# A change to a kernel

A Trainium2 kernel in Tile for eight cores. Each change is traced through the code before it is run; then its result is given, and at the end why.

## The inputs

From the reference program:

~~~python
kernel_name = 'mk_macaron_d2_jaxref_r8_9ac717'
~~~

The reference program's inputs, by name, type and shape, before any split over the cores:

~~~text
L0_attn_x: bfloat16 [1, 2048, 128]
L0_attn_Wq: bfloat16 [128, 128]
L0_attn_bq: bfloat16 [128]
L0_attn_Wk: bfloat16 [128, 128]
L0_attn_bk: bfloat16 [128]
L0_attn_Wv: bfloat16 [128, 128]
L0_attn_bv: bfloat16 [128]
L0_attn_Wo: bfloat16 [128, 128]
L0_attn_bo: bfloat16 [128]
L0_attn_qk_scale: bfloat16 [1, 1, 1, 1]
L0_ffn_gate_W: bfloat16 [8, 128]
L0_ffn_expert_W: bfloat16 [8, 128, 128]
L0_ffn_out_W: bfloat16 [128, 128]
L1_attn_Wqkv: bfloat16 [384, 128]
L1_attn_bqkv: bfloat16 [384]
L1_attn_Wout: bfloat16 [128, 128]
L1_attn_bout: bfloat16 [128]
L1_ffn_group_centroids: bfloat16 [8, 128]
L1_ffn_expert_centroids: bfloat16 [32, 128]
L1_ffn_bias: bfloat16 [32]
L1_ffn_wg: bfloat16 [32, 128, 256]
L1_ffn_wu: bfloat16 [32, 128, 256]
L1_ffn_wd: bfloat16 [32, 256, 128]
L1_ffn_sg: bfloat16 [128, 256]
L1_ffn_su: bfloat16 [128, 256]
L1_ffn_sd: bfloat16 [256, 128]
~~~

## The kernel

This version passes the check below.

~~~python
import contextlib
import ml_dtypes
import numpy as np
from concourse import bass, mybir
F32 = mybir.dt.float32
BF = mybir.dt.bfloat16
ACT = mybir.ActivationFunctionType
ALU = mybir.AluOpType
AX = mybir.AxisListType
CORES = [list(range(8))]
CAP = 320.0
SAFE = 60.0
KV = 286
NT = 4
NU = 8
def input_shard_spec():
    return {}
def _consts():
    p = np.arange(128)
    ident = np.eye(128, dtype=np.float32)
    tri = (p[:, None] < p[None, :]).astype(np.float32)
    hm = np.stack([p // 8 == j for j in (0, 1, 2, 3, 8, 9, 10, 11)] + [(p // 8) % 8 == j for j in (4, 5, 6, 7)], 1).astype(np.float32)
    cb = np.concatenate([ident, tri, np.ones((128, 128), np.float32), hm], 1)
    inv = (1.0 / 10000.0 ** (np.arange(0, 8, 2, dtype=np.float32) / np.float32(8))).astype(np.float32)
    per = np.zeros((8, 128, 32), np.float32)
    d = np.arange(8)
    sign = np.where(d < 4, -1.0, 1.0).astype(np.float32)
    for r in range(8):
        for h in range(2):
            pos = (h * 1024 + r * 128 + p).astype(np.float32)
            fr = pos[:, None] * inv[d % 4][None, :]
            per[r, :, h * 8:h * 8 + 8] = np.cos(fr)
            per[r, :, 16 + h * 8:24 + h * 8] = np.sin(fr) * sign[None, :]
    low = (np.arange(8)[None, :] < np.arange(8)[:, None]).astype(np.float32)
    low = np.repeat(low[:, None, :, None], 128, 3)
    return cb, per, low
def kernel(tc, ins, outs):
    nc = tc.nc
    V, S, G, T = nc.vector, nc.scalar, nc.gpsimd, nc.tensor
    pid = nc.sync.partition_id()
    cb_np, per_np, low_np = _consts()
    cb_d = nc.inline_tensor(cb_np.astype(ml_dtypes.bfloat16), name="cb_const")
    per_d = nc.inline_tensor(per_np, name="per_const")
    low_d = nc.inline_tensor(low_np.astype(ml_dtypes.bfloat16), name="low_const")
    with contextlib.ExitStack() as es:
        cp = es.enter_context(tc.sbuf_pool(name="cp", bufs=1))
        wk = es.enter_context(tc.sbuf_pool(name="wk", bufs=2))
        ptp = es.enter_context(tc.sbuf_pool(name="ptp", bufs=6))
        qd = es.enter_context(tc.sbuf_pool(name="qd", bufs=4))
        sp = es.enter_context(tc.psum_pool(name="sp", bufs=2))
        op = es.enter_context(tc.psum_pool(name="op", bufs=1))
        gp = es.enter_context(tc.psum_pool(name="gp", bufs=2))
        yp = es.enter_context(tc.psum_pool(name="yp", bufs=1))
        def ct(shape, dt, name):
            return cp.tile(shape, dt, name=name, tag=name)
        def wt(shape, dt, name):
            return wk.tile(shape, dt, name=name, tag=name)
        ctag = ["g"]
        act_free = [True]
        evac2 = [True]
        def pt_(shape, dt, name):
            if ctag[0] == "g":
                return gp.tile(shape, dt, name=name, tag="g")
            return sps_(shape, dt, name) if ctag[0] == "sps" else oacc_(shape, dt, name)
        def oacc_(shape, dt, name):
            t = op.tile([128, 1024 if dt == BF else 512], dt, name=name, tag="oacc")
            return view(t, shape)
        def sps_(shape, dt, name):
            t = sp.tile([128, 2048 if dt == BF else 1024], dt, name=name, tag="sps")
            return view(t, shape)
        def view(t, shape):
            n = int(np.prod(shape[1:]))
            v = t[0:shape[0], 0:n]
            if len(shape) == 3:
                v = v.rearrange("p (a b) -> p a b", b=shape[2])
            elif len(shape) == 4:
                v = v.rearrange("p (a b c) -> p a b c", b=shape[2], c=shape[3])
            elif len(shape) == 5:
                v = v.rearrange("p (a b c d) -> p a b c d", b=shape[2], c=shape[3], d=shape[4])
            return v
        xin = ct([128, 2, 128], BF, "xin")
        nc.sync.dma_start(out=xin[:], in_=ins["L0_attn_x"].rearrange("b (h r p) d -> r p (b h) d", h=2, p=128)[bass.ds(pid, 1)].rearrange("r p h d -> (r p) h d"))
        cbt = ct([128, 396], BF, "cbt")
        S.dma_start(out=cbt[:], in_=cb_d[:, :])
        identb, tri, onesb, hmaskb = cbt[:, 0:128], cbt[:, 128:256], cbt[:, 256:384], cbt[:, 384:396]
        gw = ct([8, 128], BF, "gw")
        S.dma_start(out=gw[:], in_=ins["L0_ffn_gate_W"][:, :])
        ow = ct([128, 128], BF, "ow")
        S.dma_start(out=ow[:], in_=ins["L0_ffn_out_W"][:, :])
        ew = ct([128, 2, 128], BF, "ew")
        S.dma_start(out=ew[:], in_=ins["L0_ffn_expert_W"][0:2, :, :].rearrange("e h d -> h e d"))
        wqkv0 = ct([128, 3, 128], BF, "wqkv0")
        for i, n in enumerate(["Wq", "Wk", "Wv"]):
            nc.sync.dma_start(out=wqkv0[:, i, :], in_=ins["L0_attn_" + n][:, :])
        brow0 = ct([1, 3, 128], BF, "brow0")
        for i, n in enumerate(["bq", "bk", "bv"]):
            S.dma_start(out=brow0[:, i, :], in_=ins["L0_attn_" + n].rearrange("(o n) -> o n", o=1))
        qsc = ct([1, 1], BF, "qsc")
        nc.sync.dma_start(out=qsc[:], in_=ins["L0_attn_qk_scale"].rearrange("a b c d -> (a b c) d"))
        bo_row = ct([1, 2, 128], BF, "bo_row")
        nc.sync.dma_start(out=bo_row[:, 0, :], in_=ins["L0_attn_bo"].rearrange("(o n) -> o n", o=1))
        nc.sync.dma_start(out=bo_row[:, 1, :], in_=ins["L1_attn_bout"].rearrange("(o n) -> o n", o=1))
        per = ct([128, 32], F32, "per")
        nc.sync.dma_start(out=per[:], in_=per_d[bass.ds(pid, 1), :, :].rearrange("a p f -> (a p) f"))
        low = ct([1, 8, 128], BF, "low")
        nc.sync.dma_start(out=low[:], in_=low_d[bass.ds(pid, 1)].rearrange("a o r f -> (a o) r f"))
        wo0 = ct([128, 128], BF, "wo0")
        nc.sync.dma_start(out=wo0[:], in_=ins["L0_attn_Wo"][:, :])
        cen = ct([40, 128], BF, "cen")
        nc.sync.dma_start(out=cen[0:8, :], in_=ins["L1_ffn_group_centroids"][:, :])
        nc.sync.dma_start(out=cen[8:40, :], in_=ins["L1_ffn_expert_centroids"][:, :])
        eb_row = ct([1, 32], BF, "eb_row")
        nc.sync.dma_start(out=eb_row[:], in_=ins["L1_ffn_bias"].rearrange("(o n) -> o n", o=1))
        w1 = ct([128, 3, 128], BF, "w1")
        nc.sync.dma_start(out=w1[:], in_=ins["L1_attn_Wqkv"].rearrange("(s p) i -> p s i", p=128))
        brow1 = ct([1, 3, 128], BF, "brow1")
        nc.sync.dma_start(out=brow1[:], in_=ins["L1_attn_bqkv"].rearrange("(o s n) -> o s n", o=1, s=3))
        wo1 = ct([128, 128], BF, "wo1")
        nc.sync.dma_start(out=wo1[:], in_=ins["L1_attn_Wout"][:, :])
        sgw = ct([128, 256], BF, "sgw")
        suw = ct([128, 256], BF, "suw")
        sdw = ct([128, 2, 128], BF, "sdw")
        nc.sync.dma_start(out=sgw[:], in_=ins["L1_ffn_sg"][:, :])
        nc.sync.dma_start(out=suw[:], in_=ins["L1_ffn_su"][:, :])
        nc.sync.dma_start(out=sdw[:], in_=ins["L1_ffn_sd"].rearrange("(p c) d -> p c d", c=2))
        wgt = ct([128, 32, 256], BF, "wgt")
        wut = ct([128, 32, 256], BF, "wut")
        wdt = ct([128, 32, 2, 128], BF, "wdt")
        mhalf = ct([128, 1], F32, "mhalf")
        G.memset(mhalf[:], -0.5)
        onesf = ct([1, 128], F32, "onesf")
        G.memset(onesf[:], 1.0)
        xs = [ct([128, 128], F32, "x%d" % h) for h in range(2)]
        identf = ct([128, 128], F32, "identf")
        G.tensor_copy(identf[:], identb)
        kvs = [[ct([128, KV], BF, "kv%d%d" % (l, h)) for h in range(2)] for l in range(2)]
        for l in range(2):
            for h in range(2):
                G.memset(kvs[l][h][:, 128:KV], 1.0)
        gwT = ct([128, 8], F32, "gwT")
        Amat = ct([128, 2, 128], BF, "Amat")
        w1T = ct([128, 3, 128], BF, "w1T")
        wo1T = ct([128, 128], BF, "wo1T")
        cenT = ct([128, 40], F32, "cenT")
        ebb = ct([128, 32], F32, "ebb")
        biasb = [ct([128, 128], F32, "bias%d" % l) for l in range(2)]
        qsb = ct([128, 1], F32, "qsb")
        hmask = ct([128, 12, 128], BF, "hmask")
        cntas = [[ct([1, 8, 33], BF, "cnta%d%d" % (l, h)) for h in range(2)] for l in range(2)]
        kvas = [[ct([128, 8, KV], BF, "kva%d%d" % (l, h)) for h in range(2)] for l in range(2)]
        qms = [[ct([128, 12, 128], BF, "qm%d" % h) for h in range(2)]] * 2
        def layernorm(x, need_f32, need_norm=False, tag="xtb"):
            st = wt([128, 6], F32, "st")
            mv = wt([128, 2], F32, "mv")
            V.bn_stats(st[:], x[:])
            V.bn_aggr(mv[:], st[:])
            rs = wt([128, 1], F32, "rs")
            ve = wt([128, 1], F32, "ve")
            V.tensor_scalar_add(ve[:], mv[:, 1:2], 1e-5)
            G.tensor_tensor(out=rs[:], in0=ve[:], in1=mhalf[:], op=ALU.pow)
            dt = F32 if need_f32 else BF
            xl = wt([128, 128], dt, "xl%d" % need_f32)
            V.tensor_scalar(out=xl[:], in0=x[:], scalar1=mv[:, 0:1], scalar2=rs[:], op0=ALU.subtract, op1=ALU.mult)
            ps = pt_([128, 128], dt, "lnps")
            T.transpose(ps[:], xl[:], identf[:] if need_f32 else identb)
            xtb = wt([128, 128], BF, "%s%d" % (tag, need_f32))
            xtf = rn = None
            if need_f32:
                xtf = wt([128, 128], F32, "xtf")
                V.tensor_copy(xtf[:], ps[:])
                if evac2[0]:
                    S.copy(xtb[:], ps[:])
                else:
                    V.tensor_copy(xtb[:], ps[:])
            else:
                V.tensor_copy(xtb[:], ps[:])
            if need_norm:
                n2 = wt([128, 1], F32, "n2")
                V.tensor_tensor(out=n2[:], in0=rs[:], in1=rs[:], op=ALU.mult)
                V.scalar_tensor_tensor(out=n2[:], in0=mv[:, 1:2], scalar=128.0, in1=n2[:], op0=ALU.mult, op1=ALU.mult)
                rn = wt([128, 1], F32, "rn")
                G.tensor_tensor(out=rn[:], in0=n2[:], in1=mhalf[:], op=ALU.pow)
                V.tensor_scalar_min(rn[:], rn[:], 1e12)
            return xtb, xtf, rn
        def ffn0(h, by_tanh=False):
            x = xs[h]
            xtb, xtf, _ = layernorm(x, True)
            yield
            lg = pt_([128, 8], F32, "lg")
            T.matmul(lg[:], lhsT=xtf[:], rhs=gwT[:], start=True, stop=True)
            o = pt_([128, 2, 128], F32, "ffo")
            T.matmul(o[:], lhsT=xtb[:], rhs=Amat[:], start=True, stop=True)
            mx = wt([128, 1], F32, "mx")
            V.tensor_reduce(out=mx[:], in_=lg[:], axis=AX.X, op=ALU.max, negate=True)
            ex = wt([128, 8], F32, "ex")
            sm = wt([128, 1], F32, "sm")
            if by_tanh:
                V.tensor_scalar_mul(mx[:], mx[:], 0.5)
                S.activation(ex[:], lg[:], ACT.Tanh, bias=mx[:], scale=0.5)
                den = wt([128, 8], F32, "den")
                V.tensor_scalar(out=den[:], in0=ex[:], scalar1=-1.0, scalar2=1.0, op0=ALU.mult, op1=ALU.add)
                V.reciprocal(den[:], den[:])
                V.scalar_tensor_tensor(out=ex[:], in0=ex[:], scalar=1.0, in1=den[:], op0=ALU.add, op1=ALU.mult)
                yield
                V.tensor_reduce(out=sm[:], in_=ex[:], axis=AX.X, op=ALU.add)
            else:
                S.activation(ex[:], lg[:], ACT.Exp, bias=mx[:], accum_out=sm[:])
                yield
            thr = wt([128, 1], F32, "thr")
            V.tensor_scalar_mul(thr[:], sm[:], 0.3)
            V.reciprocal(sm[:], sm[:])
            gt = wt([128, 8], F32, "gt")
            cn = wt([128, 2], F32, "cn")
            V.tensor_scalar(out=gt[:], in0=ex[:], scalar1=thr[:], scalar2=0.0, op0=ALU.is_gt, op1=ALU.add, accum_out=cn[:, 1:2])
            V.tensor_scalar(out=cn[:, 0:1], in0=cn[:, 1:2], scalar1=-1.0, scalar2=8.0, op0=ALU.mult, op1=ALU.add)
            cs = wt([128, 2], F32, "cs")
            V.scalar_tensor_tensor(out=cs[:], in0=ex[:, 0:2], scalar=sm[:], in1=cn[:], op0=ALU.mult, op1=ALU.mult)
            for e in range(2):
                V.scalar_tensor_tensor(out=x[:], in0=o[:, e, :], scalar=cs[:, e:e + 1], in1=x[:], op0=ALU.mult, op1=ALU.add)
            yield
        def qkv(l, h):
            x = xs[h]
            xtb, _, _ = layernorm(x, False)
            yield
            pq = pt_([128, 3, 128], F32, "pq")
            T.matmul(pq[:], lhsT=xtb[:], rhs=(wqkv0 if l == 0 else w1T)[:], start=True, stop=False)
            T.matmul(pq[:], lhsT=onesb[0:1, :], rhs=(brow0 if l == 0 else brow1)[:], start=False, stop=True)
            kv = kvs[l][h]
            qn = wt([128, 2, 128], BF, "qn")
            qk3 = pq[:, 0:2, :].rearrange("p s (h d) -> p (s h) d", d=8)
            qn3 = qn[:].rearrange("p s (h d) -> p (s h) d", d=8)
            if l == 0:
                sq = wt([128, 256], F32, "sq")
                S.activation(sq[:], pq[:, 0:2, :].rearrange("p s d -> p (s d)"), ACT.Square)
                nr = wt([128, 32], F32, "nr")
                V.tensor_reduce(out=nr[:], in_=sq[:].rearrange("p (h d) -> p h d", d=8), axis=AX.X, op=ALU.add)
                S.activation(nr[:], nr[:], ACT.Sqrt)
                V.tensor_scalar_add(nr[:], nr[:], 1e-6)
                V.reciprocal(nr[:], nr[:])
                V.tensor_scalar_mul(nr[:, 0:16], nr[:, 0:16], qsb[:])
                V.tensor_tensor(out=qn3, in0=qk3, in1=nr[:].unsqueeze(2).to_broadcast([128, 32, 8]), op=ALU.mult)
            else:
                t1 = wt([128, 32, 8], F32, "t1")
                V.tensor_tensor(out=t1[:], in0=qk3, in1=per[:, h * 8:h * 8 + 8].unsqueeze(1).to_broadcast([128, 32, 8]), op=ALU.mult)
                t2 = wt([128, 32, 8], F32, "t2")
                for u in range(2):
                    V.tensor_tensor(out=t2[:, :, u * 4:u * 4 + 4], in0=qk3[:, :, (1 - u) * 4:(1 - u) * 4 + 4],
                                    in1=per[:, 16 + h * 8 + u * 4:16 + h * 8 + u * 4 + 4].unsqueeze(1).to_broadcast([128, 32, 4]), op=ALU.mult)
                V.tensor_tensor(out=qn3, in0=t1[:], in1=t2[:], op=ALU.add)
            S.copy(kv[:, 128:272].rearrange("p (k c) -> p k c", c=18)[:, :, 0:16], pq[:, 2, :].rearrange("p (k c) -> p k c", c=16))
            yield
            pT = pt_([128, 2, 128], BF, "qkT")
            T.transpose(pT[:, 1, :], qn[:, 1, :], identb)
            V.tensor_copy(kv[:, 0:128], pT[:, 1, :])
            T.transpose(pT[:, 0, :], qn[:, 0, :], identb)
            qT = wt([128, 128], BF, "qT")
            V.tensor_copy(qT[:], pT[:, 0, :])
            for j in range(0, 12, 6):
                V.tensor_tensor(out=qms[l][h][:, j:j + 6, :], in0=hmask[:, j:j + 6, :], in1=qT[:].unsqueeze(1).to_broadcast([128, 6, 128]), op=ALU.mult)
            yield
            kva = kvas[l][h]
            with tc.collective(replica_groups=CORES, shared_outs=[kva[:]], sems=1) as cc:
                (recv,) = cc.sems
                cc.remote_dma_broadcast_einops(kva[:], kv[:], remote_sem=recv, repeat="R p f -> S p R f")
                cc.wait_inc(recv, 16, acquire=[kva[:]])
            if l == 1:
                V.tensor_tensor(out=x[:], in0=x[:], in1=biasb[l][:], op=ALU.add)
                yield
                q2 = wt([128, 256], F32, "q2")
                qf = qn[:].rearrange("p s d -> p (s d)")
                G.tensor_tensor(out=q2[:], in0=qf, in1=qf, op=ALU.mult)
                n8 = wt([128, 32], F32, "n8")
                V.tensor_reduce(out=n8[:], in_=q2[:].rearrange("p (h d) -> p h d", d=8), axis=AX.X, op=ALU.add)
                nx = wt([128, 1], F32, "nx")
                V.tensor_reduce(out=nx[:], in_=n8[:], axis=AX.X, op=ALU.max)
                V.tensor_scalar(out=nx[:], in0=nx[:], scalar1=float(SAFE * np.sqrt(8.0)), scalar2=None, op0=ALU.is_le)
                V.tensor_tensor(out=nx[:], in0=nx[:], in1=safe0[:], op=ALU.mult)
                V.tensor_scalar(out=risk[h][:], in0=nx[:], scalar1=-1.0, scalar2=1.0, op0=ALU.mult, op1=ALU.add)
            yield
        def row_max(l, qh):
            mm = wt([128, 16, 2], F32, "mm")
            for hd in range(16):
                hb, ip = hd // 8, (hd // 4) % 2
                rows = slice(64 * hb * ip, 64 * hb * ip + (64 if ip else 128))
                lq = qms[l][qh][rows, (8 if ip else 4 * hb) + hd % 4, :]
                for kh in range(2):
                    ps = sps_([128, 8, 128], F32, "smax")
                    for a in range(2):
                        T.matmul(ps[:, 4 * a:4 * a + 4, :], lhsT=lq, rhs=kvas[l][kh][rows, 4 * a:4 * a + 4, 0:128], start=True, stop=True)
                    V.tensor_reduce(out=mm[:, hd, kh:kh + 1], in_=ps[:].rearrange("p a b -> p (a b)"), axis=AX.X, op=ALU.max)
            nmx = wt([128, 16], F32, "nmx")
            V.tensor_reduce(out=nmx[:], in_=mm[:], axis=AX.X, op=ALU.max, negate=True)
            hi = wt([128, 16], BF, "nhi")
            V.tensor_copy(hi[:], nmx[:])
            V.tensor_tensor(out=nmx[:], in0=nmx[:], in1=hi[:], op=ALU.subtract)
            dg = wt([128, 512], BF, "dg")
            V.memset(dg[:], 0.0)
            V.tensor_copy(dg[:, 0:496:33], hi[:])
            V.tensor_copy(dg[:, 16:512:33], nmx[:])
            rows = wt([128, 32, 128], BF, "ye")[0:32, 0:16, :]
            for hd in range(16):
                pm = pt_([32, 128], BF, "pm")
                T.transpose(pm[:], dg[:, hd * 32:hd * 32 + 32], identb)
                V.tensor_copy(rows[:, hd, :], pm[:])
            return rows
        last_av = []
        oaccs = {}
        lastpt = []
        def attn(l, qh, kh, wide):
            scale = 1.0 if l == 0 else float(1.0 / np.sqrt(np.float32(8)))
            if kh == 0:
                oaccs[l, qh] = oacc_([128, 512], F32, "oacc%d%d" % (l, qh))
            oacc = oaccs[l, qh]
            pts = {}
            mrows = row_max(l, qh) if guard[0] else None
            def av(r):
                for jp, i in ([(jp, i) for jp in range(2) for i in (1, 3, 0, 2)] if wide else
                              [(jp, 2 * i2 + i) for i2 in range(2) for jp in range(2) for i in range(2)]):
                        T.matmul(
                            oacc[32 * i:32 * i + 32, jp * 256:(jp + 1) * 256],
                            lhsT=kvas[l][kh][:, r, 128 + 18 * (2 * i + jp):160 + 18 * (2 * i + jp)],
                            rhs=pts[r, i % 2][:, i // 2, jp * 256:(jp + 1) * 256],
                            start=(kh == 0 and r == 0 and jp == 0), stop=(kh == 1 and r == 7),
                            skip_group_check=True,
                        )
            for r in range(8):
                first = (l, qh, kh, r) == (1, 0, 1, 0)
                with tc.manual_schedule(engines={mybir.EngineType.PE}) if first else contextlib.nullcontext():
                  for ip in range(2):
                      st = sps_([128, 2, 512], F32, "st")
                      for a in range(2):
                          T.matmul(
                              st[:, a, :],
                              lhsT=kvas[l][kh][64 * a * ip:64 * a * ip + (64 if ip else 128), r, 0:128],
                              rhs=qms[l][qh][64 * a * ip:64 * a * ip + (64 if ip else 128), 8 if ip else 4 * a:12 if ip else 4 * a + 4, :],
                              start=True, stop=not guard[0],
                          )
                          if guard[0]:
                              T.matmul(st[:, a, :], lhsT=onesb[0:32, :], rhs=mrows[:, 8 * a + 4 * ip:8 * a + 4 * ip + 4, :], start=False, stop=True)
                      pt = ptp.tile([128, 2, 512], BF, name="pt", tag="pt")
                      S.activation(pt[:], st[:], ACT.Exp, scale=scale)
                      pts[r, ip] = pt
                      lastpt[:] = [pt]
                      if ip == 1 and r > 0:
                          av(r - 1)
                      elif ip == 1 and kh == 1:
                          last_av.pop()()
                      if not first:
                          yield
            if kh == 0:
                last_av.append(lambda: av(7))
            else:
                av(7)
        def post(l, h):
            x = xs[h]
            osb = wt([128, 2, 2, 128], F32, "osb")
            of = osb[:].rearrange("p a b c -> p (a b c)")
            V.tensor_copy(of[:], oaccs[l, h][:])
            yield
            ot = (pt_ if ctag[0] == "g" else sps_)([128, 2, 2, 4, 32], F32, "ot")
            for jp in range(2):
                for hf in range(2):
                    T.transpose(ot[:, jp, hf, :, :], osb[:, jp, hf, :], identf[:])
            rc = wt([128, 2, 2, 4], F32, "rc")
            V.reciprocal(rc[:], ot[:, :, :, :, 16])
            at = wt([128, 128], BF, "at")
            av = at[:].rearrange("p (i j f d) -> p f j i d", i=4, j=2, f=2, d=8)
            for hf in range(2):
                V.tensor_tensor(
                    out=av[:, hf], in0=ot[:, :, hf, :, hf * 8:hf * 8 + 8],
                    in1=rc[:, :, hf, :].unsqueeze(3).to_broadcast([128, 2, 4, 8]), op=ALU.mult)
            yield
            pT = pt_([128, 128], BF, "atT_")
            T.transpose(pT[:], at[:], identb)
            atT = wt([128, 128], BF, "atT")
            V.tensor_copy(atT[:], pT[:])
            po = pt_([128, 128], F32, "po")
            T.matmul(po[:], lhsT=atT[:], rhs=(wo0 if l == 0 else wo1T)[:], start=True, stop=True)
            V.tensor_tensor(out=x[:], in0=po[:], in1=x[:], op=ALU.add)
            yield
        lnd, gates, outs_e, combined = {}, {}, {}, {}
        guard = [False]
        risk = [ct([128, 1], F32, "risk%d" % h) for h in range(2)]
        safe0 = ct([128, 1], F32, "safe0")
        for h in range(2):
            G.memset(risk[h][:], 0.0)
        def router(l, h):
            x = xs[h]
            xtb, xtf, rn = layernorm(x, True, True, "xr")
            lnd[l, h] = xtb
            yield
            raw = pt_([128, 40], F32, "raw")
            T.matmul(raw[:], lhsT=xtf[:], rhs=cenT[:], start=True, stop=True)
            g8 = wt([128, 8], F32, "g8")
            V.max(out=g8[:], in_=raw[:, 0:8])
            ms = wt([128, 32], F32, "ms")
            V.scalar_tensor_tensor(out=ms[:], in0=raw[:, 8:40], scalar=rn[:], in1=ebb[:], op0=ALU.mult, op1=ALU.add)
            pen = wt([128, 8], F32, "pen")
            V.tensor_scalar(out=pen[:], in0=raw[:, 0:8], scalar1=g8[:, 3:4], scalar2=-1.0, op0=ALU.is_ge, op1=ALU.add)
            msv = ms[:].rearrange("p (g k) -> p g k", k=4)
            V.scalar_tensor_tensor(out=msv, in0=pen[:].unsqueeze(2).to_broadcast([128, 8, 4]), scalar=1e9, in1=msv, op0=ALU.mult, op1=ALU.add)
            yield
            e8 = wt([128, 8], F32, "e8")
            V.max(out=e8[:], in_=ms[:])
            M = wt([128, 33], BF, "M")
            V.tensor_copy(M[:, 32:33], risk[h][:])
            V.tensor_scalar(out=M[:, 0:32], in0=ms[:], scalar1=e8[:, 3:4], scalar2=None, op0=ALU.is_ge)
            pc = pt_([1, 33], F32, "pc")
            T.matmul(pc[:], lhsT=onesb[:, 0:1], rhs=M[:], start=True, stop=True)
            cnt = wt([1, 33], BF, "cnt")
            V.tensor_copy(cnt[:], pc[:])
            cnta = cntas[l][h]
            with tc.collective(replica_groups=CORES, shared_outs=[cnta[:]], sems=1) as cc:
                (recv,) = cc.sems
                cc.remote_dma_broadcast_einops(cnta[:], cnt[:], remote_sem=recv, repeat="R p f -> S p R f")
                cc.wait_inc(recv, 16, acquire=[cnta[:]])
            yield
            nm = wt([128, 1], F32, "nm")
            V.tensor_scalar_mul(nm[:], e8[:, 0:1], -0.5)
            tt = wt([128, 32], F32, "tt")
            S.activation(tt[:], ms[:], ACT.Tanh, bias=nm[:], scale=0.5)
            td = wt([128, 32], F32, "td")
            V.tensor_scalar(out=td[:], in0=tt[:], scalar1=-1.0, scalar2=1.0, op0=ALU.mult, op1=ALU.add)
            V.reciprocal(td[:], td[:])
            gx = wt([128, 32], F32, "gx")
            V.scalar_tensor_tensor(out=gx[:], in0=tt[:], scalar=1.0, in1=td[:], op0=ALU.add, op1=ALU.mult)
            sm = wt([128, 1], F32, "gsm")
            V.tensor_tensor(out=gx[:], in0=gx[:], in1=M[:, 0:32], op=ALU.mult)
            V.tensor_reduce(out=sm[:], in_=gx[:], axis=AX.X, op=ALU.add)
            V.reciprocal(sm[:], sm[:])
            V.tensor_scalar_mul(gx[:], gx[:], sm[:])
            yield
            pos = pt_([128, 32], F32, "pos")
            T.matmul(pos[:], lhsT=tri, rhs=M[:, 0:32], start=True, stop=False)
            if h == 1:
                for r in range(8):
                    T.matmul(pos[:], lhsT=onesb[0:1, :], rhs=cntas[l][0][:, r, 0:32], start=False, stop=False)
            for r in range(8):
                T.matmul(pos[:], lhsT=low[:, r, :], rhs=cnta[:, r, 0:32], start=False, stop=(r == 7))
            gk = wt([128, 32], F32, "gk")
            V.scalar_tensor_tensor(out=gk[:], in0=pos[:], scalar=CAP, in1=gx[:], op0=ALU.is_lt, op1=ALU.mult)
            dg = ct([128, 32, 128], BF, "dgk")
            for e in range(0, 32, 4):
                G.tensor_tensor(out=dg[:, e:e + 4, :], in0=identb.unsqueeze(1).to_broadcast([128, 4, 128]),
                                in1=gk[:, e:e + 4].unsqueeze(2).to_broadcast([128, 4, 128]), op=ALU.mult)
            gates[l, h] = dg
            yield
        def wg_(e):
            return (sgw[:, :] if e < 0 else wgt[:, e, :]).rearrange("d (p c) -> d c p", c=2)
        def wu_(e):
            return (suw[:, :] if e < 0 else wut[:, e, :]).rearrange("d (p c) -> d c p", c=2)
        moes = {}
        def moe(l, h, ntanh):
            while (l, h) not in lnd:
                yield
            xtb = lnd[l, h]
            ye = wt([128, 32, 128], BF, "ye")
            hsh = wt([128, 1, 2, 128], BF, "hsh")
            pend = []
            cur = [None]
            def flush(keep):
                while len(pend) > keep:
                    e, hs = pend.pop(0)
                    if e % 4 == 0:
                        cur[0] = yp.tile([128, 4, 128], F32, name="yq", tag="yT")
                    for c in range(2):
                        T.matmul(cur[0][:, e % 4, :], lhsT=hs[:, c, :], rhs=wdt[:, e, c, :], start=(c == 0), stop=(c == 1))
                    if e % 4 == 3:
                        (S.copy if act_free[0] and (e < 24 or l == 1 or h == 0) else V.tensor_copy)(ye[:, e - 3:e + 1, :], cur[0][:])
            def upart(es, a_, half):
                n = len(es)
                if not half and 2 * ntanh <= es[0] < 2 * (ntanh + nu):
                    u = up[:, es[0] - 2 * ntanh:es[0] - 2 * ntanh + n]
                else:
                    u = gp.tile([128, 2, 2, 128], F32, name="u", tag="g")
                    for k, e in enumerate(es):
                        for c in range(2):
                            T.matmul(u[:, k, c, :], lhsT=wu_(e)[:, c, :], rhs=xtb[:], start=True, stop=True)
                hs = hsh if es[0] < 0 else ptp.tile([128, 2, 2, 128], BF, name="hs", tag="hs")
                if half:
                    V.scalar_tensor_tensor(out=hs[:, 0:n], in0=a_, scalar=0.5, in1=u[:, 0:n], op0=ALU.mult, op1=ALU.mult)
                else:
                    if False:
                        us = qd.tile([128, 2, 2, 128], BF, name="us", tag="th")
                        S.copy(us[:, 0:n], u[:, 0:n])
                        u = us
                    V.tensor_tensor(out=hs[:, 0:n], in0=a_, in1=u[:, 0:n], op=ALU.mult)
                if es[0] >= 0:
                    for k, e in enumerate(es):
                        pend.append((e, hs[:, k]))
            for p in range(ntanh):
                es = [2 * p, 2 * p + 1]
                g = gp.tile([128, 2, 2, 128], F32, name="g", tag="g")
                for k, e in enumerate(es):
                    for c in range(2):
                        T.matmul(g[:, k, c, :], lhsT=wg_(e)[:, c, :], rhs=xtb[:], start=True, stop=True)
                th = qd.tile([128, 2, 2, 128], BF, name="th", tag="th")
                S.activation(th[:], g[:], ACT.Tanh, scale=0.5)
                a_ = qd.tile([128, 2, 2, 128], BF, name="a_", tag="a_")
                V.scalar_tensor_tensor(out=a_[:], in0=th[:], scalar=1.0, in1=g[:], op0=ALU.add, op1=ALU.mult)
                upart(es, a_[:], True)
                flush(2)
                yield
            moes[l, h] = True
            yield
            up, nu = None, 0
            if h == 0:
                nu = NU
                up = ct([128, 2 * NU, 2, 128], BF, "up")
                for p in range(nu):
                    u = gp.tile([128, 2, 2, 128], F32, name="u", tag="g")
                    for k in range(2):
                        for c in range(2):
                            T.matmul(u[:, k, c, :], lhsT=wu_(2 * (p + ntanh) + k)[:, c, :], rhs=xtb[:], start=True, stop=True)
                    V.tensor_copy(up[:, 2 * p:2 * p + 2], u[:])
                    yield
                moes[l, h, 1] = True
                yield
            rest = list(range(2 * ntanh, 32))
            quads = [rest[i:i + 4] for i in range(0, len(rest), 4)] + [[-1]]
            sgs = {}
            zb = []
            def hold():
                if not zb:
                    z = wt([128, 1], F32, "zb")
                    V.tensor_scalar(out=z[:], in0=lastpt[0][:, 0, 0:1], scalar1=0.0, scalar2=0.0, op0=ALU.is_lt, op1=ALU.mult)
                    zb.append(z)
                return zb[0][:]
            def gpart(q):
                es = quads[q]
                n = len(es)
                g = sps_([128, 4, 2, 128], F32, "gq")
                for k, e in enumerate(es):
                    for c in range(2):
                        T.matmul(g[:, k, c, :], lhsT=wg_(e)[:, c, :], rhs=xtb[:], start=True, stop=True)
                sg = ptp.tile([128, 4, 2, 128], BF, name="sg", tag="sg")
                S.activation(sg[:, 0:n], g[:, 0:n], ACT.Silu, bias=hold())
                sgs[q] = sg
            LA = 2
            for q in range(min(LA, len(quads))):
                gpart(q)
                yield
            for q in range(len(quads)):
                for k in range(0, len(quads[q]), 2):
                    es = quads[q][k:k + 2]
                    upart(es, sgs[q][:, k:k + len(es)], False)
                    flush(2)
                    yield
                if q + LA < len(quads):
                    gpart(q + LA)
            flush(0)
            outs_e[l, h] = (ye, hsh)
            yield
        def combine(l, h):
            while (l, h) not in gates or (l, h) not in outs_e:
                yield
            x = xs[h]
            ye, hsh = outs_e[l, h]
            dg = gates[l, h]
            ya = oacc_([128, 4, 128], F32, "ya") if h == 1 else yp.tile([128, 4, 128], F32, name="ya", tag="yT")
            for c in range(2):
                T.matmul(ya[:, 0, :], lhsT=hsh[:, 0, c, :], rhs=sdw[:, c, :], start=(c == 0), stop=False)
            for e in range(32):
                T.matmul(ya[:, 0, :], lhsT=dg[:, e, :], rhs=ye[:, e, :], start=False, stop=(e == 31))
            V.scalar_tensor_tensor(out=x[:] if l == 0 else obs[h][:], in0=ya[:, 0, :], scalar=0.5, in1=x[:], op0=ALU.mult, op1=ALU.add)
            combined[l, h] = True
            yield
        obs = [ct([128, 128], BF, "ob%d" % h) for h in range(2)]
        oalls = [ct([128, 8, 128], BF, "oall%d" % h) for h in range(2)]
        def out_half(h):
            ob = obs[h]
            oall = oalls[h]
            with tc.collective(replica_groups=CORES, shared_outs=[oall[:]], sems=1) as cc:
                (recv,) = cc.sems
                cc.remote_dma_broadcast_einops(oall[:], ob[:], remote_sem=recv, repeat="R p f -> S p R f")
                cc.wait_inc(recv, 16, acquire=[oall[:]])
            nc.sync.dma_start(
                out=outs[0][0, h * 1024:(h + 1) * 1024, :].rearrange("(r p) d -> p r d", p=128), in_=oall[:])
            yield
        def prep0():
            pw = pt_([128, 128], BF, "pw")
            T.transpose(pw[:], ow[:], identb)
            owT = wt([128, 128], BF, "owT")
            V.tensor_copy(owT[:], pw[:])
            pw = pt_([128, 8], BF, "pwg")
            T.transpose(pw[:], gw[:], identb[0:8, 0:8])
            V.tensor_copy(gwT[:], pw[:])
            pA = pt_([128, 2, 128], F32, "pA")
            for e in range(2):
                T.matmul(pA[:, e, :], lhsT=ew[:, e, :], rhs=owT[:], start=True, stop=True)
            S.mul(Amat[:], pA[:], 0.5)
        def prep_qs():
            G.tensor_copy(hmask[:], hmaskb.unsqueeze(2).to_broadcast([128, 12, 128]))
            qsf = wt([1, 1], F32, "qsf")
            V.tensor_copy(qsf[:], qsc[:])
            pqs = pt_([128, 1], F32, "pqs")
            T.matmul(pqs[:], lhsT=onesf[0:1, :], rhs=qsf[:], start=True, stop=True)
            V.tensor_copy(qsb[:], pqs[:])
            lo_ = wt([128, 1], F32, "qslo")
            V.tensor_scalar(out=safe0[:], in0=qsb[:], scalar1=SAFE, scalar2=None, op0=ALU.is_le)
            V.tensor_scalar(out=lo_[:], in0=qsb[:], scalar1=-SAFE, scalar2=None, op0=ALU.is_ge)
            V.tensor_tensor(out=safe0[:], in0=safe0[:], in1=lo_[:], op=ALU.mult)
        def bias_prep(l):
            pbb = pt_([128, 128], F32, "pbb")
            T.matmul(pbb[:], lhsT=onesb[0:1, :], rhs=bo_row[:, l, :], start=True, stop=True)
            V.tensor_copy(biasb[l][:], pbb[:])
        def bias_add():
            for h in range(2):
                V.tensor_tensor(out=xs[h][:], in0=xs[h][:], in1=biasb[0][:], op=ALU.add)
            yield
        def prep1():
            z = wt([128, 1], F32, "z1")
            V.tensor_scalar(out=z[:], in0=lastpt[0][:, 0, 0:1], scalar1=0.0, scalar2=0.0, op0=ALU.is_lt, op1=ALU.mult)
            identz = wt([128, 128], BF, "identz")
            V.tensor_scalar_add(identz[:], identb, z[:])
            cf_ = wt([40, 128], F32, "cenf")
            V.tensor_scalar_add(cf_[:], cen[:], z[0:40, :])
            cs_ = wt([40, 128], F32, "cens")
            V.tensor_tensor(out=cs_[:], in0=cf_[:], in1=cf_[:], op=ALU.mult)
            cn_ = wt([40, 1], F32, "cenn")
            V.tensor_reduce(out=cn_[:], in_=cs_[:], axis=AX.X, op=ALU.add)
            G.tensor_tensor(out=cn_[:], in0=cn_[:], in1=mhalf[0:40, 0:1], op=ALU.pow)
            V.tensor_scalar_min(cn_[:], cn_[:], 1e12)
            V.tensor_scalar_mul(cf_[:], cf_[:], cn_[:])
            yield
            pw1 = pt_([128, 3, 128], BF, "pw1")
            for i in range(3):
                T.transpose(pw1[:, i, :], w1[:, i, :], identz[:])
            V.tensor_copy(w1T[:], pw1[:])
            yield
            pw = pt_([128, 128], BF, "pw2")
            T.transpose(pw[:], wo1[:], identz[:])
            V.tensor_copy(wo1T[:], pw[:])
            yield
            bias_prep(1)
            yield
            bias_prep(0)
            yield from bias_add()
            peb = pt_([128, 32], F32, "peb")
            T.matmul(peb[:], lhsT=onesb[0:1, :], rhs=eb_row[:], start=True, stop=True)
            V.tensor_copy(ebb[:], peb[:])
            yield
            yield
            pcn = pt_([128, 40], F32, "pcn")
            T.transpose(pcn[:], cf_[:], identf[0:40, 0:40])
            V.tensor_copy(cenT[:], pcn[:])
            yield
        def run(*gens):
            live = list(gens)
            while live:
                for g in list(live):
                    try:
                        next(g)
                    except StopIteration:
                        live.remove(g)
        def chain(*gens):
            for g in gens:
                yield from g
        def merge(main, side, ratio, lead=0):
            acc = 0.0
            for _ in range(lead):
                next(side, None)
            for _ in main:
                acc += ratio
                while acc >= 1.0:
                    acc -= 1.0
                    next(side, None)
            for _ in side:
                pass
        def until(gen, cond):
            for _ in gen:
                if cond():
                    return
                yield
        def tagged(gen, tag):
            while True:
                ctag[0] = tag
                try:
                    next(gen)
                except StopIteration:
                    ctag[0] = "g"
                    return
                ctag[0] = "g"
                yield
        def warm(rhs, n):
            d = yp.tile([128, 4, 128], F32, name="warm", tag="yT")
            for _ in range(n):
                T.matmul(d[:], lhsT=identb, rhs=rhs, start=True, stop=True)
        def urgent(gen):
            while True:
                with contextlib.nullcontext():
                    try:
                        next(gen)
                    except StopIteration:
                        return
                yield
        def load_experts():
            for w in (wgt, wut, wdt):
                V.tensor_copy(w[0:1, :, 0:1].rearrange("p (a b) c -> p a (b c)", a=4)[:, :, 0:1] if w is not wdt else w[0:1, :, 0, 0:1].rearrange("p (a b) c -> p a (b c)", a=4)[:, :, 0:1],
                              kvas[0][1][0:1, 0:4, 0:1])
            for q in range(4):
                e = slice(q * 8, q * 8 + 8)
                nc.sync.dma_start(out=wgt[:, e, :], in_=ins["L1_ffn_wg"][e].rearrange("e d h -> d e h"))
                nc.sync.dma_start(out=wut[:, e, :], in_=ins["L1_ffn_wu"][e].rearrange("e d h -> d e h"))
                nc.sync.dma_start(out=wdt[:, e, :, :], in_=ins["L1_ffn_wd"][e].rearrange("e (p c) d -> p e c d", c=2))
            yield
        def program():
            for st in (oaccs, lnd, gates, outs_e, combined, moes):
                st.clear()
            act_free[0] = evac2[0] = True
            ctag[0] = "g"
            for h in range(2):
                V.tensor_copy(xs[h][:], xin[:, h, :])
            run(ffn0(0), tagged(ffn0(1), "sps"))
            pre = wt([128, 1], F32, "pre")
            S.activation(pre[:], xs[1][:, 0:1], ACT.Square)
            S.activation(pre[:], pre[:], ACT.Sqrt)
            if not guard[0]:
                prep_qs()
            run(qkv(0, 0), tagged(qkv(0, 1), "sps"))
            act_free[0] = False
            evac2[0] = False
            merge(chain(attn(0, 0, 0, True), attn(0, 0, 1, True)), chain(iter([None] * 6), *([bias_add()] if guard[0] else [prep1(), load_experts()])), 0.5)
            mA = []
            def par(*gens):
                live = list(gens)
                while live:
                    for g in list(live):
                        try:
                            next(g)
                        except StopIteration:
                            live.remove(g)
                    yield
            def sideA(l, pre, nt):
                yield from pre
                m = moe(l, 0, nt)
                mA.append(m)
                yield from par(router(l, 0), until(m, lambda: (l, 0) in moes))
            merge(attn(0, 1, 0, True), sideA(0, chain(post(0, 0), ffn0(0)), NT), 1.2)
            with contextlib.nullcontext():
                merge(attn(0, 1, 1, True), until(mA[0], lambda: (0, 0, 1) in moes), 0.5)
            act_free[0] = True
            warm(lastpt[0][:, 0, :], 6)
            def chainB():
                yield from post(0, 1)
                yield from ffn0(1, True)
                r = router(0, 1)
                for _ in range(4):
                    next(r)
                    yield
                while (0, 0) not in combined:
                    yield
                yield from qkv(1, 0)
                yield from r
            run(urgent(tagged(chainB(), "oacc")), chain(mA.pop(), combine(0, 0), moe(0, 1, 0), combine(0, 1)))
            act_free[0] = False
            merge(attn(1, 0, 0, True), qkv(1, 1), 0.5)
            for _ in attn(1, 0, 1, True):
                pass
            merge(attn(1, 1, 0, True), sideA(1, post(1, 0), NT), 1.2)
            with contextlib.nullcontext():
                merge(attn(1, 1, 1, True), until(mA[0], lambda: (1, 0, 1) in moes), 0.5)
            act_free[0] = True
            warm(lastpt[0][:, 0, :], 6)
            run(urgent(tagged(chain(post(1, 1), router(1, 1)), "oacc")), chain(mA.pop(), combine(1, 0), par(out_half(0), moe(1, 1, 0)), combine(1, 1), out_half(1)))
        prep0()
        program()
        fl = wt([1, 2, 8], F32, "fl")
        for h in range(2):
            V.tensor_copy(fl[:, h, :], cntas[1][h][:, :, 32])
        fs = wt([1, 1], F32, "fs")
        V.tensor_reduce(out=fs[:], in_=fl[:].rearrange("p a b -> p (a b)"), axis=AX.X, op=ALU.add)
        fi = wt([1, 1], mybir.dt.int32, "fi")
        V.tensor_copy(fi[:], fs[:])
        rv = nc.values_load(fi[0:1, 0:1], min_val=0, max_val=2048)
        with tc.If(rv > 0):
            guard[0] = True
            program()
~~~

## The check

Each version is built for the chip and then run in the instruction-level simulator with its race detector on. The run must end, and the outputs must be finite and agree with the reference within bounds. A version can fail by a data race, a semaphore race, a deadlock, NaN or inf, wrong values, a read of memory that it has not written, or a refusal by the build. The simulator fills memory that was never written with NaN and refuses most reads of bytes that still belong to an earlier tile. Tile gives a tile its slot at its first write; tiles of one tag take their slots in the order in which the code first writes them, while other ready work may be reordered; a deadlock over slots is found when the kernel is built.

## Change 1, to the kernel above

~~~diff
--- before.py
+++ after.py
@@ -551,17 +551,19 @@
             flush(0)
             outs_e[l, h] = (ye, hsh)
             yield
-        def combine(l, h):
+        def combine(l, h, parts=0):
             while (l, h) not in gates or (l, h) not in outs_e:
                 yield
             x = xs[h]
             ye, hsh = outs_e[l, h]
             dg = gates[l, h]
-            ya = oacc_([128, 4, 128], F32, "ya") if h == 1 else yp.tile([128, 4, 128], F32, name="ya", tag="yT")
+            ya = oacc_([128, 4, 128], F32, "ya") if (l, h) == (1, 1) else yp.tile([128, 4, 128], F32, name="ya", tag="yT")
             for c in range(2):
                 T.matmul(ya[:, 0, :], lhsT=hsh[:, 0, c, :], rhs=sdw[:, c, :], start=(c == 0), stop=False)
             for e in range(32):
                 T.matmul(ya[:, 0, :], lhsT=dg[:, e, :], rhs=ye[:, e, :], start=False, stop=(e == 31))
+                if parts and e % parts == parts - 1 and e < 31:
+                    yield
             V.scalar_tensor_tensor(out=x[:] if l == 0 else obs[h][:], in0=ya[:, 0, :], scalar=0.5, in1=x[:], op0=ALU.mult, op1=ALU.add)
             combined[l, h] = True
             yield
@@ -752,9 +754,17 @@
                     yield
                 yield from qkv(1, 0)
                 yield from r
-            run(urgent(tagged(chainB(), "oacc")), chain(mA.pop(), combine(0, 0), moe(0, 1, 0), combine(0, 1)))
+            run(urgent(tagged(chainB(), "oacc")), chain(mA.pop(), combine(0, 0), moe(0, 1, 0)))
             act_free[0] = False
-            merge(attn(1, 0, 0, True), qkv(1, 1), 0.5)
+            kA = attn(1, 0, 0, True)
+            cB = combine(0, 1, 8)
+            with tc.manual_schedule(engines={mybir.EngineType.PE}):
+                for _ in range(4):
+                    next(kA)
+                    next(cB, None)
+                for _ in cB:
+                    pass
+            merge(kA, qkv(1, 1), 2.0)
             for _ in attn(1, 0, 1, True):
                 pass
             merge(attn(1, 1, 0, True), sideA(1, post(1, 0), NT), 1.2)
~~~

### Trace

1. The diff, in order.
 - `combine(l, h, parts=0)`: a new argument, default 0.
 - `ya`: the op pool's tag "oacc" is now used only for (1,1). Combine (0,1) moves to tag "yT" in `yp` (one slot, one bank).
 - A `yield` follows every `parts` expert matmuls, except the last one.
 - `run(...)` loses `combine(0, 1)`.
 - `kA = attn(1, 0, 0, True)` and `cB = combine(0, 1, 8)` are stepped alternately four times inside `tc.manual_schedule(engines={PE})`, then cB is drained. Buffers: sps, pt, oacc, yT, `dgk`, `ye`, `hsh`, `xs[1]`.
 - `merge(kA, qkv(1, 1), 2.0)` replaces the fresh attn at ratio 0.5.

2. Trip count of the new loop. With parts = 8, `e % 8 == 7 and e < 31` yields after e = 7, 15 and 23. The fourth resume runs e = 24..31, then the `V.scalar_tensor_tensor` into `x`, then the last `yield`. So four `next(cB, None)` calls emit all of combine. The drain loop only reaches StopIteration, provided that the opening `while` does not spin.

3. Could that `while` spin for ever while the program is traced? It needs `gates[0,1]` and `outs_e[0,1]`. `run` returns only when both generators have ended. chainB ends with `yield from r`, whose tail does `gates[l, h] = dg`; `moe(0, 1, 0)` sets `outs_e[l, h]` after `flush(0)`. Both keys therefore exist before cB starts. chainB itself waits on `(0, 0) not in combined`, and `combine(0, 0)` is still in the chain, so `run` also ends. Under the guard the dictionaries are cleared and refilled in the same order.

4. kA's four trips. Each `next` does one ip of one r: (0,0), (0,1), (1,0), (1,1). `first` is true only for kh = 1, so the generator yields every time and opens no manual block inside the new one. Trip 4 has ip = 1, r = 1 and calls `av(0)`, the first write of `oaccs[1,0]`. Twelve yields remain for `merge`, and `last_av.append` comes at the end as before; the kh = 1 pass pops it.

5. The yT slot. Earlier holders are the `yq` tiles of `moe(0,1,0)`, the last of which is read by `ye[:, e - 3:e + 1, :]` copies. ya's first write is the hsh matmul in trip 1, after all of them in code. That copy depends on nothing in the new block. ya is released by the Vector op in trip 4. The next yT user is the `flush` of `moe(1,0)`, much later. There is no second live yT tile.

6. The oacc slot. chainB's tagged tiles are all read out by Vector or Scalar instructions emitted earlier, so av(0) finds the slot free or waits on earlier work. Formerly ya(0,1) stood between; now it does not, so attn's accumulator and ya are live together in two different pools. PSUM total: sps 2 × 4 KiB, op 2 KiB, gp 2 × 2 KiB, yp 2 KiB = 16 KiB, unchanged and equal to the eight banks.

7. Can the interleaving spoil an accumulation? The Trainium skill's PSUM page says that a `first_mm` matmul clears written bits only in the bank and quadrants it writes. ya's group starts once at c = 0 and is alone in its bank. The matmuls between its pieces write st (sps banks) and oacc. av's `start` at jp = 0 clears each quadrant of the oacc bank once, and jp = 1 finds clear bits and overwrites. Neither group touches the other's bank.

8. Fixed PE order: is there a cycle? The order is st(0,0); hsh plus e 0..7; st(0,1); e 8..15; st(1,0); e 16..23; st(1,1), av(0); e 24..31. The third st needs the first st's slot, freed by the Scalar Exp, which needs only st(0,0) and a pt slot. There are six pt slots, and earlier pt readers (`av`, `prep1`, `warm`, `hold()`) are all emitted before. The dg matmuls need the GpSimd products of router(0,1), which wait on the cnta collective issued before the block. No collective lies inside the block. Every wait points backwards in code.

9. The guard run: `row_max` executes in kA's first trip and writes `rows` under tag "ye" (two slots) while ye(0,1) is still to be read by cB. Does it need ye(0,1)'s slot? First writes in order: rows(0,1,0), ye(0,0), rows(0,1,1), ye(0,1), rows(1,0,0). The last takes the slot of rows(0,1,1) if slots rotate, which is dead after attn(0,1,1); ye(0,0) too is dead after combine(0,0). So it can be placed while ye(0,1) lives. The next one, rows(1,0,1), comes after cB is finished. Its local `dg` uses tag "dg", not "dgk", so the gate matrix is not displaced.

10. Other operands of cB. `dgk` has one slot; its next writer is router(1,0), inside the later sideA. `hsh` has two slots; the next tile comes with moe(1,0). Both are read first in code.

11. `xs[1]` and qkv(1,1). cB's Vector op adds into `x` before `merge` starts qkv(1,1), whose layernorm reads it; Tile orders the read after that write. qkv(1,1) writes `qms[1][1]` (last read by attn(0,1)), while kA reads `qms[1][0]`. At ratio 2.0, twelve main yields give 24 side steps, more than qkv's few yields, and `for _ in side` drains the rest. `kvas[1][1]` is thus received, through `cc.wait_inc(recv, 16, ...)`, before attn(1,0,1) reads it. The collectives keep their order on every core.

12. Remaining combine calls: parts = 0 makes the new condition false; (0,0) and (1,0) used yT already, (1,1) keeps oacc. No SBUF tile is added. `lastpt` changes in kA, but `moe(0,1,0)` fixed its `hold()` tile earlier.

13. Weighing. The riskiest new access is ya in yT with a fixed PE order around it; it is closed by the alternation in step 8 and by the earlier `yq` evacuation. The inner rules of `manual_schedule` are not printed, but the passing code already uses it around attn matmuls. The new block is longer and, under the guard, holds row_max, which leaves some doubt about a build deadlock. No fault was found; the forecast is a pass.

Verdict before the run: it passes the check (chance of passing: 83 in 100).

### Result

The version passed the check.

## Why change 1 passed

A near version deadlocked:

~~~text
concourse.bass_interp.DeadlockException: Deadlock detected!
Tile oacc10_2004 (needed by I-2052, InstMatmult from kernel.py::319) is waiting for a slot of tag 'oacc' of pool 'op' (bufs=1); all of that tag's slots are held by ya_2010.
Tile pt_2129 (needed by I-2130, InstActivation from kernel.py::341) is waiting for a slot of tag 'pt' (without tag= or offset=, a tile's tag is its name) of pool 'ptp' (bufs=6); all of that tag's slots are held by pt_2008, pt_2024, pt_2037, pt_2050, pt_2073, pt_2103.
Tile st_2153 (needed by I-2154, InstMatmult from kernel.py::332) is waiting for a slot of tag 'sps' of pool 'sp' (bufs=2); all of that tag's slots are held by st_2126, st_2140.
[cut]
~~~

From that version to this one:

~~~diff
--- before.py
+++ after.py
@@ -558,5 +558,5 @@
             ye, hsh = outs_e[l, h]
             dg = gates[l, h]
-            ya = oacc_([128, 4, 128], F32, "ya") if h == 1 else yp.tile([128, 4, 128], F32, name="ya", tag="yT")
+            ya = oacc_([128, 4, 128], F32, "ya") if (l, h) == (1, 1) else yp.tile([128, 4, 128], F32, name="ya", tag="yT")
             for c in range(2):
                 T.matmul(ya[:, 0, :], lhsT=hsh[:, 0, c, :], rhs=sdw[:, c, :], start=(c == 0), stop=False)
~~~

The change fixes the order of PE instructions around two tiles that are live together: attn's accumulator `oaccs[1, 0]` and combine's `ya`. In code order `ya` is first written in trip 1 (the `hsh` matmuls), the accumulator in trip 4, when `av(0)` runs, before the last piece of combine (e = 24..31) and before the `V.scalar_tensor_tensor` that reads `ya`.

The line that keeps it right is the condition `(l, h) == (1, 1)`: combine (0,1) takes `ya` from `yp`, tag "yT", whose earlier `yq` tiles are copied out before.

The near version kept `if h == 1`, so `ya` took the single "oacc" slot. Its message says so: `oacc10_2004` waits for a slot of 'oacc' (bufs=1) held by `ya_2010`. The held PE order puts the accumulator's matmul ahead of the matmuls that finish `ya`, so `ya` can never be released. The rest follows: pt tiles wait for `av` to read them, all six are held, and Exp cannot free the two `sps` slots.

The rule, from the code and the message: with one slot per tag, the second tile's first write must not stand ahead of the first tile's last use in a fixed queue order. The kernel before the change finished combine (0,1) before attn (1,0,0) began.

On a chip. No chip run of this version is shown, and a pass in the simulator leaves that open.

The trace in hindsight. Steps 5, 6 and 8 decided it: separate single-slot tags for `ya` and the accumulator, and a PE order whose waits all point backwards. Step 6 saw that the two are "live together in two different pools", which is exactly what the near version lacked: there both needed the one "oacc" slot.

Step 11 states without its reason that qkv(1,1) "writes `qms[1][1]` (last read by attn(0,1))". The list is `* 2`, so that buffer is `qms[0][1]`, and the claim holds only through this alias; as worded it is right. 

Step 9 named the slot of rows(0,1,1) on a guess that slots rotate ("if slots rotate"); since ye(0,0) too is dead, its conclusion does not rest on that guess. Step 13's doubt about a build deadlock from the longer manual block is settled: it built, the guard branch included. Whether the simulator ran the guard arm is not shown.

To carry over. When a change interleaves two PSUM accumulations under a fixed PE order, check that their tiles do not share a one-slot tag: the later tile's first write must not precede the earlier tile's last matmul.
